# A change to a kernel

A Trainium2 kernel in Tile for eight cores. Each change is traced through the code before it is run; then its result is given, and at the end why.

## The inputs

From the reference program:

~~~python
kernel_name = 'mk_cond_resid_d4_seqx_r8_10d49c'
~~~

The reference program's inputs, by name, type and shape, before any split over the cores:

~~~text
x: bfloat16 [128, 32, 128]
cond_8: bfloat16 [128, 8]
L0_cond_skill_gate: bfloat16 [8, 128, 512]
L0_cond_skill_up: bfloat16 [8, 128, 512]
L0_cond_skill_down: bfloat16 [8, 512, 128]
L0_cond_shared_gate: bfloat16 [128, 512]
L0_cond_shared_up: bfloat16 [128, 512]
L0_cond_shared_down: bfloat16 [512, 128]
L1_cond_W_base: bfloat16 [128, 128]
L1_cond_b_base: bfloat16 [128]
L1_cond_As: bfloat16 [8, 16, 128]
L1_cond_Bs: bfloat16 [8, 128, 16]
L2_cond_weight: bfloat16 [8, 128, 128]
L2_cond_mask: bfloat16 [128, 128]
L2_cond_bias: bfloat16 [128]
L3_cond_W_up: bfloat16 [8, 256, 128]
L3_cond_b_up: bfloat16 [8, 256]
L3_cond_W_gate: bfloat16 [8, 256, 128]
L3_cond_b_gate: bfloat16 [8, 256]
L3_cond_W_down: bfloat16 [8, 128, 256]
L3_cond_b_down: bfloat16 [8, 128]
~~~

## The kernel

This version passes the check below.

~~~python
import concourse.bass as bass
from concourse.libnrt import CoreAddress, get_dma_mask_from_physical, logical_to_physical_core_id
from concourse import mybir
from concourse.dve_ops import TENSOR_MUL_SAT
BF = mybir.dt.bfloat16
F32 = mybir.dt.float32
AF = mybir.ActivationFunctionType
OP = mybir.AluOpType
AX = mybir.AxisListType
ET = mybir.EngineType
E, B = 8, 16
WD_ON_DVE = [0, 4, 10, 12, 14]
Z_ENGINE = "vavavpvvpvapvpvavpvappapavpvppvv"
ON_ACT = {'x2': [1, 0, 0, 0, 0], 'x3': [1, 1, 1, 1, 1], 'od': [1, 0, 1, 0, 1], 'mine': [1, 1, 1, 1, 1]}
BANKS = {'A': ['sel', 'pu', 'pu', 'sel', 'sel'], 'B': ['pu', 'pu', 'pu', 'pu', 'pu'], 'C': ['pg', 'pg', 'sel', 'pg', 'pg'], 'D': ['pg', 'pu', 'pu', 'pu', 'pu'], 'F': ['sel', 'sel', 'sel', 'sel', 'sel']}
GROUPS = [(0, 3), (3, 4), (7, 3), (10, 3), (13, 3)]
A8 = ("core_a", "core_b", "hbm")
def input_shard_spec():
    return {"x": (A8, None, None), "cond_8": (A8, None), "L3_cond_W_up": (A8, None, None),
            "L3_cond_W_gate": (A8, None, None), "L3_cond_W_down": (A8, None, None)}
def kernel(tc, ins, outs):
    nc = tc.nc
    with tc.sbuf_pool(name="sb", bufs=1) as sb, tc.sbuf_pool(name="wk", bufs=3) as wk, \
            tc.psum_pool(name="ps", bufs=1) as ps:
        body(tc, nc, ins, outs, sb, wk, ps)
def body(tc, nc, ins, outs, sb, wk, ps):
    pe, act, dve, pool, sp = nc.tensor, nc.scalar, nc.vector, nc.gpsimd, nc.sync
    def T(name, shape, dt=BF):
        return sb.tile(shape, dt, name=name)
    def P(name, shape, tag, dt=F32):
        return ps.tile(shape, dt, name=name, tag=tag, bufs={"pg": 3, "pu": 3, "sel": 2}[tag])
    def mm(out, lhsT, rhs, start=True, stop=True, **k):
        pe.matmul(out=out, lhsT=lhsT, rhs=rhs, start=start, stop=stop, **k)
    outer = tc.manual_schedule(engines={ET.PE, ET.SP})
    outer.__enter__()
    region = tc.manual_schedule(engines={ET.DVE, ET.Activation, ET.Pool})
    region.__enter__()
    cond = T("cond", [B, E])
    sp.dma_start(out=cond[:], in_=ins["cond_8"][:, :])
    x = T("x", [128, 4, 128])
    sp.dma_start(out=x[:], in_=ins["x"][:, :, :].rearrange("b (q j) d -> (b q) j d", j=4))
    act.preload_act_table(AF.Gelu_apprx_tanh)
    wb, as_, bs = T("wb", [128, 128]), T("as", [128, 128]), T("bs", [128, E, 16])
    gw, uw, dw = [], [], []
    for n in range(E + 1):
        gw.append(T(f"gw{n}", [128, 512]))
        uw.append(T(f"uw{n}", [128, 512]))
        dw.append(T(f"dw{n}", [128, 4, 128]))
    loads = {}
    def load_expert(n):
        g, u, d = [ins[f"L0_cond_shared_{k}"][:, :] if n == 0 else ins[f"L0_cond_skill_{k}"][n - 1] for k in ("gate", "up", "down")]
        loads["g", n] = sp.dma_start(out=gw[n][:], in_=g)
        loads["u", n] = sp.dma_start(out=uw[n][:], in_=u)
        sp.dma_start(out=dw[n][:], in_=d.rearrange("(p c) d -> p c d", c=4))
    w3u, w3g, w3d = T("w3u", [128, 2, 128]), T("w3g", [128, 2, 128]), T("w3d", [128, 256])
    w2, mk = T("w2", [128, 8, 128]), T("mk", [128, 128])
    sp.dma_start(out=w3u[:], in_=ins["L3_cond_W_up"][0].rearrange("(c h) d -> h c d", c=2))
    sp.dma_start(out=w3g[:], in_=ins["L3_cond_W_gate"][0].rearrange("(c h) d -> h c d", c=2))
    sp.dma_start(out=w3d[:], in_=ins["L3_cond_W_down"][0])
    sp.dma_start(out=bs[:], in_=ins["L1_cond_Bs"][:, :, :].rearrange("e o r -> o e r"))
    sp.dma_start(out=mk[:], in_=ins["L2_cond_mask"][:, :])
    bb, b2, bia = T("bb", [128, 1]), T("b2", [128, 1]), T("bia", [128, 640])
    dve.memset(bia[:], 0.0)
    load_expert(0)
    load_expert(1)
    for e in range(2, 4):
        load_expert(e)
    sp.dma_start(out=w2[:], in_=ins["L2_cond_weight"][:, :, :].rearrange("g (l o) t -> (g l) o t", l=16))
    for e in range(4, E + 1):
        load_expert(e)
    sp.dma_start(out=bb[:], in_=ins["L1_cond_b_base"][:].unsqueeze(1))
    sp.dma_start(out=b2[:], in_=ins["L2_cond_bias"][:].unsqueeze(1))
    sp.dma_start(out=bia[0:E, 0:256], in_=ins["L3_cond_b_up"][:, :])
    sp.dma_start(out=bia[0:E, 256:512], in_=ins["L3_cond_b_gate"][:, :])
    sp.dma_start(out=bia[0:E, 512:640], in_=ins["L3_cond_b_down"][:, :])
    wall, walld = T("wall", [128, 8, 512]), T("walld", [128, 8, 256])
    every = [T(f"every{g}", [16 * n, 8, 256]) for g, (_, n) in enumerate(GROUPS)]
    cctx = tc.collective(replica_groups=[list(range(8))], shared_outs=[wall[:], walld[:]] + [t[:] for t in every], sems=len(GROUPS) + 2)
    cc = cctx.__enter__()
    warm, ones = T("warm", [128, 128]), T("ones", [128, 512])
    od = [T(f"od{g}", [128, 96 + 16 * n]) for g, (_, n) in enumerate(GROUPS)]
    dve.memset(warm[:], 0.0)
    pwarm = P("pwarm", [128, 512], "sel")
    def keep_warm(n, out=pwarm):
        for _ in range(n):
            mm(out[:], warm[:], warm[:].unsqueeze(1).broadcast_to([128, 4, 128]))
    keep_warm(6)
    ident, identf = T("ident", [128, 128]), T("identf", [B, B], F32)
    pool.memset(ident[:], 0.0)
    pool.affine_select(out=ident[:], in_=ident[:], compare_op=OP.not_equal, fill=1.0, base=0, pattern=[[-1, 128]], channel_multiplier=1)
    tri = T("tri", [B, B])
    pool.memset(tri[:], 32.0)
    pool.affine_select(out=tri[:], in_=tri[:], compare_op=OP.is_ge, fill=0.0, base=0, pattern=[[1, B]], channel_multiplier=-1)
    iot = T("iot", [B, E], F32)
    pool.iota(iot[:], pattern=[[1, E]], base=0, channel_multiplier=0, allow_small_or_imprecise_dtypes=True)
    base = T("base", [1, E])
    pool.iota(base[:], pattern=[[512, E]], base=-32, channel_multiplier=0, allow_small_or_imprecise_dtypes=True)
    one, c32 = T("one", [1, B]), T("c32", [B, 1])
    pool.memset(one[:], 1.0)
    pool.memset(c32[:], 32.0)
    idw = T("idw", [B, 2, B], F32)
    for k in range(2):
        pool.tensor_scalar(out=idw[:, k], in0=ident[0:B, 0:B], scalar1=512.0 / (k + 1), scalar2=None, op0=OP.mult)
    pool.tensor_copy(out=identf[:], in_=ident[0:B, 0:B])
    xs = T("xs", [128, E, 512])
    pool.memset(xs[:, :, 0:32], 0.0)
    crep = T("crep", [B, E, 16])
    pool.tensor_copy(out=crep[:], in_=cond[:].unsqueeze(2).broadcast_to([B, E, 16]))
    pool.dma_start(out=wb[:], in_=ins["L1_cond_W_base"][:, :])
    pool.dma_start(out=as_[:], in_=ins["L1_cond_As"][:, :, :].rearrange("e r c -> (e r) c"))
    dl, ohtok = T("dl", [128, 16], F32), T("ohtok", [128, B, 32])
    dve.memset(ohtok[:], 0.0)
    dve.memset(ones[:], 1.0)
    for g, (_, n) in enumerate(GROUPS):
        dve.memset(od[g][:, 32 * n:], 0.0)
    dve.tensor_reduce(out=dl[:], in_=ident[:].rearrange("p (e l) -> p l e", e=E), axis=AX.X, op=OP.add)
    mx, mi = T("mx", [B, E]), T("mi", [B, E], mybir.dt.uint32)
    dve.max(out=mx[:], in_=cond[:])
    dve.max_index(out=mi[:], in_max=mx[:], in_values=cond[:])
    df, th, w12 = T("df", [B, 1], F32), T("th", [B, 1], F32), T("w12", [B, 2], F32)
    mif = T("mif", [B, 2], F32)
    dve.tensor_copy(out=mif[:], in_=mi[:, 0:2])
    dve.tensor_tensor(out=df[:], in0=mx[:, 0:1], in1=mx[:, 1:2], op=OP.subtract)
    oh = T("oh", [B, 2, E])
    dve.tensor_tensor(out=oh[:], in0=iot[:].unsqueeze(1).broadcast_to([B, 2, E]), in1=mif[:].unsqueeze(2).broadcast_to([B, 2, E]), op=OP.is_equal)
    act.activation(out=th[:], in_=df[:], func=AF.Tanh, scale=0.5)
    i16 = ident[0:B, 0:B]
    pcum = P("pcum", [B, E], "sel")
    mm(pcum[:], one[:], base[:], stop=False)
    mm(pcum[:], tri[:], oh[:, 0], start=False, stop=False)
    mm(pcum[:], tri[:], oh[:, 1], start=False)
    xt = T("xt", [128, 512])
    pxt = P("pxt", [128, 4, 128], "pg", BF)
    for j in range(4):
        pe.transpose(out=pxt[:, j], in_=x[:, j, :], identity=ident[:])
    pyc = P("pyc", [128, B], "pu")
    mm(pyc[:], crep[:].rearrange("b e l -> b (e l)"), i16)
    yc, yb, yc2 = T("yc", [128, B], F32), T("yb", [128, 16, B]), T("yc2", [128, B], F32)
    act.copy(out=xt[:].rearrange("p (q j) -> p j q", j=4), in_=pxt[:])
    act.copy(out=yc[:], in_=pyc[:])
    posf, junk = T("posf", [B, 2], F32), T("junk", [B, 2, E], F32)
    for k in range(2):
        dve.scalar_tensor_tensor(out=junk[:, k], in0=pcum[:], scalar=1.0, in1=oh[:, k], op0=OP.mult, op1=OP.mult, accum_out=posf[:, k:k + 1])
    prow = P("prow", [1, 72], "sel")
    mm(prow[:, 40:72], mif[:, 0:1], idw[:].rearrange("p k b -> p (k b)"))
    mm(prow[:, 32:40], c32[:], oh[:, 0], stop=False)
    mm(prow[:, 32:40], c32[:], oh[:, 1], start=False)
    for k in range(2):
        mm(prow[:, B * k:B * k + B], posf[:, k:k + 1], identf[:])
    dve.tensor_scalar(out=w12[:, 0:1], in0=th[:], scalar1=0.5, scalar2=0.5, op0=OP.mult, op1=OP.add)
    dve.tensor_scalar(out=w12[:, 1:2], in0=th[:], scalar1=-0.5, scalar2=0.5, op0=OP.mult, op1=OP.add)
    whl = T("whl", [B, 2, 2])
    dve.tensor_copy(out=whl[:, 0], in_=w12[:])
    dve.tensor_tensor(out=whl[:, 1], in0=w12[:], in1=whl[:, 0], op=OP.subtract)
    idx = T("idx", [1, 72], mybir.dt.int32)
    dve.tensor_copy(out=idx[:, 0:32], in_=prow[:, 0:32])
    dve.tensor_scalar(out=idx[:, 32:40], in0=prow[:, 32:40], scalar1=32.0, scalar2=None, op0=OP.max)
    dve.tensor_copy(out=idx[:, 40:72], in_=prow[:, 40:72])
    pw = P("pw", [128, 3, B], "sel")
    for k in range(2):
        for q in range(2):
            mm(pw[:, k], whl[:, q, k:k + 1].broadcast_to([B, 128]), i16, start=q == 0, stop=q == 1)
    mm(pw[0:E, 2], oh[:, 0], i16)
    p3 = P("p3", [128, 8, 128], "pu", BF)
    for c in range(2):
        pe.transpose(out=p3[:, c], in_=w3u[:, c], identity=ident[:])
        pe.transpose(out=p3[:, 2 + c], in_=w3g[:, c], identity=ident[:])
        pe.transpose(out=p3[:, 4 + c], in_=w3d[:, 128 * c:128 * c + 128], identity=ident[:])
    pe.transpose(out=p3[:, 6], in_=bs[:].rearrange("p e r -> p (e r)"), identity=ident[:])
    pe.transpose(out=p3[:, 7], in_=mk[:], identity=ident[:])
    mine3, mine3d, bsT, mkt = T("mine3", [128, 512]), T("mine3d", [128, 256]), T("bsT", [128, 128]), T("mkt", [128, 16, 8])
    act.copy(out=mine3[:], in_=p3[:, 0:4])
    act.copy(out=bsT[:], in_=p3[:, 6])
    def regs(engine, lo, hi, top):
        return nc.values_load_multi_w_load_instructions(idx[0:1, lo:hi], engines=[engine], min_val=0, max_val=top,
                                                        skip_runtime_bounds_check_because="slots and counts are computed above and bounded by 8 regions of 512 columns")[1]
    posv, posa, posp = regs(ET.DVE, 0, 32, 4064), regs(ET.Activation, 0, 32, 4064), regs(ET.Pool, 0, 32, 4064)
    region.__exit__(None, None, None)
    xsf = xs[:].rearrange("p e n -> p (e n)")
    moves = []
    for j in range(32):
        k, b = divmod(j, B)
        src = xt[:, 32 * b:32 * b + 32]
        n = (0, 2, 0, 1, 2, 0, 1, 2, 0, 0, 2)[j % 11]
        m = (dve.tensor_copy, act.copy, pool.tensor_copy)[n](out=xsf[:, bass.ds((posv, posa, posp)[n][j], 32)], in_=src)
        for o in moves:
            tc.declare_no_dep(m.ins, o.ins, reason="no two slots overlap")
        moves.append(m)
    region = tc.manual_schedule(engines={ET.DVE, ET.Activation, ET.Pool})
    region.__enter__()
    pool.tensor_tensor(out=wb[:], in0=wb[:], in1=ident[:], op=OP.add)
    pool.tensor_scalar(out=yc2[:], in0=yc[:], scalar1=2.0, scalar2=None, op0=OP.mult)
    pool.tensor_tensor(out=yb[:], in0=yc[:].unsqueeze(1).broadcast_to([128, 16, B]), in1=dl[:].unsqueeze(2).broadcast_to([128, 16, B]), op=OP.mult)
    bbf = T("bbf", [128, 2], F32)
    shp = {}
    def shapes(nm, et, eng):
        n = regs(et, 32, 40, 512)
        shp[nm] = [eng.shape_register(e) for e in range(E)]
        for h in range(2):
            eng.move_shape(shp[nm][4 * h:4 * h + 4], [[(1, v)] for v in n[4 * h:4 * h + 4]])
    shapes("pe", ET.PE, pe)
    dve.tensor_copy(out=mine3d[:], in_=p3[:, 4:6])
    dve.tensor_copy(out=mkt[:].rearrange("p l o -> p (l o)"), in_=p3[:, 7])
    shapes("dve", ET.DVE, dve)
    bsy = T("bsy", [128, B, 128])
    for q in range(4):
        pool.tensor_tensor(out=bsy[:, 4 * q:4 * q + 4], in0=bsT[:].unsqueeze(1).broadcast_to([128, 4, 128]),
                           in1=yc2[:, 4 * q:4 * q + 4].unsqueeze(2).broadcast_to([128, 4, 128]), op=OP.mult)
    cc.remote_dma_broadcast_einops(wall[:], mine3[:], remote_sem=cc.sems[-1], repeat="R p f -> S p R f")
    tc.add_manual_dep(cc.last_trigger.ins, loads["u", 3].ins.name, mybir.DependencyInfo(mybir.DependencyClass.Sync, mybir.DependencyReason.DATA), reason="weights that are used earlier come first")
    wk12, xb = T("wk12", [128, 2, B], F32), T("xb", [128, 512])
    m2t, lt = T("m2t", [128, B, 16, 8]), T("lt", [128, B, 128])
    pieces = {}
    def l_piece(q):
        p = pieces["l", q] = P("pl", [128, 4, 128], "sel")
        mm(p[:], wb[:], ident[:].unsqueeze(1).broadcast_to([128, 4, 128]), stop=False)
        mm(p[:], as_[:], bsy[:, 4 * q:4 * q + 4], start=False)
    def l_out(q):
        act.copy(out=lt[:, 4 * q:4 * q + 4], in_=pieces["l", q][:])
    def m2_piece(q):
        p = pieces["m", q] = P("psel", [128, 2, 16, B], "sel")
        for k in range(2):
            mm(p[:, k], w2[:, 2 * q + k, :], yb[:])
    def m2_out(q):
        dve.tensor_tensor(out=m2t[:, :, :, 2 * q:2 * q + 2].rearrange("p b l o -> p o l b"), in0=pieces["m", q][:],
                          in1=mkt[:, :, 2 * q:2 * q + 2].rearrange("p l o -> p o l").unsqueeze(3).broadcast_to([128, 2, 16, B]), op=OP.mult)
    wsu, wsd = [T(f"wsu{b}", [128, 512]) for b in range(B)], [T(f"wsd{b}", [128, 256]) for b in range(B)]
    ei = {}
    def ws_begin():
        cc.wait_inc(cc.sems[-1], 16, acquire=[wall[:]])
        ei[0], ei[1] = regs(ET.Pool, 40, 56, 3584), regs(ET.DVE, 40, 56, 3584)
    def wsd_begin():
        cc.wait_inc(cc.sems[-2], 16, acquire=[walld[:]])
        ei[2] = regs(ET.Pool, 56, 72, 1792)
    def ws(b):
        on_dve = b % 4 == 3
        (dve if on_dve else pool).tensor_copy(out=wsu[b][:], in_=wall[:].rearrange("p r f -> p (r f)")[:, bass.ds(ei[on_dve][b], 512)])
    def wsd_copy(b):
        on_dve = False
        (dve if on_dve else pool).tensor_copy(out=wsd[b][:], in_=walld[:].rearrange("p r f -> p (r f)")[:, bass.ds(ei[2 + on_dve][b], 256)])
    def send_d():
        cc.remote_dma_broadcast_einops(walld[:], mine3d[:], remote_sem=cc.sems[-2], repeat="R p f -> S p R f")
        tc.add_manual_dep(cc.last_trigger.ins, loads["g", E - 1].ins.name, mybir.DependencyInfo(mybir.DependencyClass.Sync, mybir.DependencyReason.DATA), reason="the experts' weights come first")
    ohs = T("ohs", [E, B])
    def small_out():
        act.copy(out=wk12[:], in_=pw[:, 0:2])
        act.copy(out=ohs[:], in_=pw[0:E, 2])
        pool.tensor_copy(out=ohtok[0:E], in_=ohs[:].unsqueeze(2).broadcast_to([E, B, 32]))
    def small_late():
        pool.tensor_copy(out=bbf[:, 0:1], in_=bb[:])
        pool.tensor_copy(out=bbf[:, 1:2], in_=b2[:])
    ys = T("ys", [128, E * 512])
    hx, py, pgs, pus, ges = {}, {}, {}, {}, {}
    def down(i):
        n, c = divmod(i, 4)
        if c == 0:
            py[n] = P("py", [128, 512], "sel")
            if n == 0:
                mm(py[0][:], ident[:], xt[:], stop=False)
        if n == 0:
            mm(py[0][:], dw[0][:, c, :], hx.pop(i)[:], start=False, stop=c == 3)
            return
        r = shp["pe"][n - 1]
        mm(py[n][:].shape_from_register(r), dw[n][:, c, :], hx.pop(i)[:].shape_from_register(r), start=c == 0, stop=c == 3)
    def y_out(n):
        if n == 0:
            act.copy(out=xb[:], in_=py[0][:])
            return
        d, a, y = shp["dve"][n - 1], shp["act"][n - 1], ys[:, 512 * (n - 1):512 * n]
        if n == E:
            dve.custom_op(TENSOR_MUL_SAT, out=y.shape_from_register(d), in0=ones[:].shape_from_register(d), in1=py[n][:].shape_from_register(d), s0=3.3e38, s1=-3.3e38)
        else:
            act.activation(out=y.shape_from_register(a), in_=py[n][:].shape_from_register(a), func=AF.Copy)
    def first(w, p, i):
        n, c = divmod(i, 4)
        if n == 0:
            return mm(p[:], w[0][:, c::4], xt[:])
        r = shp["pe"][n - 1]
        g = pe.matmul(out=p[:].shape_from_register(r), lhsT=w[n][:, c::4], rhs=xs[:, n - 1].shape_from_register(r), start=True, stop=True)
        if i == 4 and w is gw:
            for m in moves:
                tc.add_manual_dep(g.ins, m.ins.name, mybir.DependencyInfo(mybir.DependencyClass.Sync, mybir.DependencyReason.DATA), reason="all slots are filled")
    def gate(i):
        pgs[i] = P("pg", [128, 512], "pg")
        first(gw, pgs[i], i)
    def up(i):
        pus[i] = P("pu", [128, 512], "pu")
        first(uw, pus[i], i)
    def gelu(i):
        ges[i] = wk.tile([128, 512], BF, name="gx", bufs=10)
        if i < 4:
            act.activation(out=ges[i][:], in_=pgs.pop(i)[:], func=AF.Gelu_apprx_tanh)
        else:
            a = shp["act"][i // 4 - 1]
            act.activation(out=ges[i][:].shape_from_register(a), in_=pgs.pop(i)[:].shape_from_register(a), func=AF.Gelu_apprx_tanh)
        if i == 3:
            shapes("act", ET.Activation, act)
    def prod(i):
        hx[i] = wk.tile([128, 512], BF, name="hx", bufs=16)
        if i < 4:
            dve.tensor_tensor(out=hx[i][:], in0=ges.pop(i)[:], in1=pus.pop(i)[:], op=OP.mult)
        else:
            d = shp["dve"][i // 4 - 1]
            dve.custom_op(TENSOR_MUL_SAT, out=hx[i][:].shape_from_register(d), in0=ges.pop(i)[:].shape_from_register(d),
                          in1=pus.pop(i)[:].shape_from_register(d), s0=3.3e38, s1=-3.3e38)
    def ws_dve(q):
        if q == 0:
            ws_begin()
            for b in range(B):
                if b % 4 != 3:
                    ws(b)
            send_d()
            small_late()
        ws(4 * q + 3)
    kinds = {"g": gate, "u": up, "G": gelu, "H": prod, "d": down, "Y": y_out, "l": l_piece, "L": l_out, "m": m2_piece, "M": m2_out,
             "w": ws_dve, "s": lambda q: small_out()}
    script = ("g0 g1 g2 u0 G0 u1 G1 u2 H0 G2 g3 H1 g4 s0 u3 G3 g5 d0 H2 G4 G5 g6 u4 g7 H3 d1 G6 G7 g8 u5 d2 G8 H4 g9 H5 u6 g10 G9 d3 H6 G10 u7 g11 u8 l0 H7 Y0 H8 G11 "
              "g12 u9 L0 g13 u10 H9 m0 H10 g14 u11 G12 u12 M0 G13 l1 G14 H11 g15 g16 L1 H12 u13 g17 d4 H13 d5 u14 d6 u15 H14 G15 d7 u16 G16 m1 H15 G17 g18 H16 Y1 g19 "
              "u17 G18 u18 M1 l2 G19 H17 u19 L2 H18 m2 H19 M2 m3 g20 g21 g22 M3 u20 G20 u21 u22 G21 l3 G22 H20 g23 H21 g24 L3 g25 d8 H22 u23 d9 d10 u24 w0 d11 G23 "
              "u25 w1 G24 d12 d13 H23 G25 d14 g26 H24 d15 Y2 g27 G26 g28 H25 u26 G27 d16 u27 H26 G28 d17 g29 u28 H27 Y3 g30 d18 G29 g31 H28 u29 G30 d19 d20 H29 G31 "
              "u30 d21 g32 H30 Y4 g33 u31 g34 G32 d22 H31 d23 G33 u32 u33 G34 d24 H32 g35 d25 Y5 u34 H33 d26 G35 d27 H34 u35 d28 Y6 d29 H35 d30 d31 d32 w2 Y7 d33 d34 "
              "d35 w3 Y8")
    for w in script.split():
        kinds[w[0]](int(w[1:]))
    wsd_begin()
    act.preload_act_table(AF.Silu)
    n_g = len(GROUPS)
    ei[3] = regs(ET.DVE, 56, 72, 1792)
    z, x2, x3 = T("z", [128, B, 2, 32]), T("x2", [128, B, 32]), T("x3", [128, B, 32])
    s3, h3 = ([T(f"{m}{g}", [128, 2, 32 * n]) for g, (_, n) in enumerate(GROUPS)] for m in ("s3_", "h3_"))
    mine = [T(f"mine{g}", [16 * n, 256]) for g, (_, n) in enumerate(GROUPS)]
    def junk(n):
        keep_warm(n, P("junk_ps", [128, 512], "sel"))
    def scaled(i):
        b, k = divmod(i, 2)
        out, w, at = z[:, b, k], wk12[:, k, b:b + 1], B * k + b
        if Z_ENGINE[i] == "v":
            dve.tensor_scalar(out=out, in0=ys[:, bass.ds(posv[at], 32)], scalar1=w, scalar2=None, op0=OP.mult)
        elif Z_ENGINE[i] == "a":
            act.activation(out=out, in_=ys[:, bass.ds(posa[at], 32)], func=AF.Copy, scale=w)
        else:
            pool.tensor_tensor(out=out, in0=ys[:, bass.ds(posp[at], 32)], in1=w.broadcast_to([128, 32]), op=OP.mult)
    def wd(b):
        v = b in WD_ON_DVE
        (dve if v else pool).tensor_copy(out=wsd[b][:], in_=walld[:].rearrange("p r f -> p (r f)")[:, bass.ds(ei[2 + v][b], 256)])
    def add_bias(kind, g, out, in_, col):
        if ON_ACT[kind][g]:
            act.activation(out=out, in_=in_, func=AF.Identity, bias=bbf[:, col:col + 1])
        else:
            dve.tensor_scalar(out=out, in0=in_, scalar1=bbf[:, col:col + 1], scalar2=None, op0=OP.add)
    def copy(kind, g):
        return act.copy if ON_ACT[kind][g] else dve.tensor_copy
    class Tail:
        def __init__(self, g):
            self.g, (self.b0, self.n) = g, GROUPS[g]
            self.bs_ = range(self.b0, self.b0 + self.n)
            self.s = slice(self.b0, self.b0 + self.n)
            self.oh = ohtok[:, self.s].rearrange("p b n -> p (b n)")
        def bank(self, name, shape, w):
            return P(f"{name}_{self.g}", shape, BANKS[w][self.g])
        def bx(self):
            self.p2 = self.bank("p2", [128, self.n, 32], "A")
            for j, b in enumerate(self.bs_):
                mm(self.p2[:, j], lt[:, b], xb[:, 32 * b:32 * b + 32], start=j == 0, stop=False, skip_group_check=True)
        def bs(self):
            for j, b in enumerate(self.bs_):
                for k in range(2):
                    mm(self.p2[:, j], lt[:, b], z[:, b, k], start=False, stop=j == self.n - 1 and k == 1, skip_group_check=True)
        def x2(self):
            add_bias("x2", self.g, x2[:, self.s], self.p2[:], 0)
        def x3m(self):
            self.p3 = self.bank("p3", [128, self.n, 32], "B")
            mm(self.p3[:], ident[:], x2[:, self.s], stop=False, skip_group_check=True)
            for j, b in enumerate(self.bs_):
                mm(self.p3[:, j], m2t[:, b].rearrange("p l o -> p (l o)"), x2[:, b], start=False, stop=j == self.n - 1, skip_group_check=True)
        def x3(self):
            add_bias("x3", self.g, x3[:, self.s], self.p3[:], 1)
        def bias(self):
            self.pgu = self.bank("pgu", [128, 4, 128], "C")[:, :, 0:32 * self.n]
            for c in range(4):
                mm(self.pgu[:, c], bia[:, 128 * c:128 * c + 128], self.oh, start=c == 0, stop=False, skip_group_check=True)
        def up(self):
            for c in range(4):
                for j, b in enumerate(self.bs_):
                    mm(self.pgu[:, c, 32 * j:32 * j + 32], wsu[b][:, 128 * c:128 * c + 128], x3[:, b], start=False, stop=c == 3 and j == self.n - 1, skip_group_check=True)
        def silu(self):
            act.activation(out=s3[self.g][:], in_=self.pgu[:, 0:2], func=AF.Silu)
        def h(self):
            dve.tensor_tensor(out=h3[self.g][:], in0=s3[self.g][:], in1=self.pgu[:, 2:4], op=OP.mult)
        def down(self):
            self.pd = self.bank("pd", [128, self.n, 32], "D")
            mm(self.pd[:], ident[:], x3[:, self.s], start=True, stop=False, skip_group_check=True)
            mm(self.pd[:], bia[:, 512:640], self.oh, start=False, stop=False, skip_group_check=True)
            for j, b in enumerate(self.bs_):
                for c in range(2):
                    mm(self.pd[:, j], wsd[b][:, 128 * c:128 * c + 128], h3[self.g][:, c, 32 * j:32 * j + 32], start=False, stop=j == self.n - 1 and c == 1, skip_group_check=True)
        def od(self):
            copy("od", self.g)(out=od[self.g][:, 0:32 * self.n].rearrange("p (t m) -> p t m", t=2), in_=self.pd[:].rearrange("p b (n t) -> p t (b n)", t=2))
        def pf(self):
            m = 16 * self.n
            self.pf_ = self.bank("pf", [96, 256], "F")
            for t in range(2):
                mm(self.pf_[:, 128 * t:128 * t + 128], od[self.g][:, m * t:m * t + 96], ident[:])
        def mine(self):
            copy("mine", self.g)(out=mine[self.g][:], in_=self.pf_[0:16 * self.n])
    tails = [Tail(g) for g in range(n_g)]
    script = ("junk:2 bx:0 wd:1 bx:1 bias:0 wd:2 bx:2 z:4 bias:1 z:0 z:6 z:5 z:1 bx:3 z:2 bias:3 z:11 z:3 z:7 z:13 z:9 z:10 z:12 z:8 bs:0 z:19 z:14 z:20 z:16 z:15 "
              "bs:1 z:17 z:18 x2:0 z:25 z:21 z:27 z:22 bs:2 z:23 x2:1 z:24 x3m:0 z:26 bx:4 wd:0 wd:5 x2:2 x3m:1 x3:0 bs:3 z:31 z:28 wd:4 x3m:2 x3:1 z:29 z:30 up:0 "
              "x2:3 wd:6 x3:2 up:1 wd:10 silu:0 wd:12 wd:9 wd:14 bs:4 wd:3 h:0 x3m:3 silu:1 bias:2 x2:4 wd:7 x3:3 up:2 h:1 down:0 wd:11 silu:2 x3m:4 wd:13 down:1 "
              "od:0 x3:4 h:2 wd:8 up:3 od:1 pf:0 wd:15 bias:4 silu:3 pf:1 mine:0 up:4 h:3 mine:1 down:2 silu:4 down:3 od:2 h:4 pf:2 od:3 down:4 mine:2 pf:3 od:4 "
              "mine:3 pf:4 mine:4")
    for w in script.split():
        f, g = w.split(":")
        if f in ("z", "wd", "junk"):
            {"z": scaled, "wd": wd, "junk": junk}[f](int(g))
        else:
            getattr(tails[int(g)], f)()
    region.__exit__(None, None, None)
    outer.__exit__(None, None, None)
    o = outs[0][:, :, :].rearrange("(r b) (n t) d -> b n r (t d)", r=8, t=2)
    for arm in tc.SwitchCoreId([ET.Pool, ET.SP], n=128):
        chip = arm.logical - arm.logical % 8
        phys = [logical_to_physical_core_id(chip + r, arm.node_id_4) for r in range(8)]
        me, peer = phys[arm.logical % 8], CoreAddress.from_physical(phys[0])
        mask = get_dma_mask_from_physical(me, phys[0])
        for g in range(n_g):
            if arm.logical % 8 == 0:
                pool.tensor_copy(out=every[g][:, 0], in_=mine[g][:])
                continue
            cc.remote_dma(every[g][:, arm.logical % 8], mine[g][:], remote_sem=cc.sems[g], pid=peer.pnc, routing_id=peer.rid, dma_engine_mask=mask)
        if arm.logical % 8 == 0:
            total = sum(bin(get_dma_mask_from_physical(p, phys[0])).count("1") for p in phys[1:])
            for g, (b0, n) in enumerate(GROUPS):
                cc.wait_inc(cc.sems[g], total, acquire=[every[g][:]])
                for lo, hi in ((0, n),) if n < 4 else ((0, 2), (2, n)):
                    sp.dma_start(out=o[b0 + lo:b0 + hi].rearrange("b n r f -> (b n) r f"), in_=every[g][16 * lo:16 * hi])
    cctx.__exit__(None, None, None)
~~~

## The check

Each version is built for the chip and then run in the instruction-level simulator with its race detector on. The run must end, and the outputs must be finite and agree with the reference within bounds. A version can fail by a data race, a semaphore race, a deadlock, NaN or inf, wrong values, a read of memory that it has not written, or a refusal by the build. The simulator fills memory that was never written with NaN and refuses most reads of bytes that still belong to an earlier tile. Tile gives a tile its slot at its first write; tiles of one tag take their slots in the order in which the code first writes them, while other ready work may be reordered; a deadlock over slots is found when the kernel is built.

## Change 1, to the kernel above

~~~diff
--- before.py
+++ after.py
@@ -11,7 +11,7 @@
 E, B = 8, 16
 WD_ON_DVE = [0, 4, 10, 12, 14]
 Z_ENGINE = "vavavpvvpvapvpvavpvappapavpvppvv"
-ON_ACT = {'x2': [1, 0, 0, 0, 0], 'x3': [1, 1, 1, 1, 1], 'od': [1, 0, 1, 0, 1], 'mine': [1, 1, 1, 1, 1]}
+ON_ACT = {'x2': [1, 0, 0, 0, 0], 'x3': [1, 1, 1, 1, 1], 'od': [1, 0, 1, 0, 1], 'mine': [1, 0, 1, 1, 1]}
 BANKS = {'A': ['sel', 'pu', 'pu', 'sel', 'sel'], 'B': ['pu', 'pu', 'pu', 'pu', 'pu'], 'C': ['pg', 'pg', 'sel', 'pg', 'pg'], 'D': ['pg', 'pu', 'pu', 'pu', 'pu'], 'F': ['sel', 'sel', 'sel', 'sel', 'sel']}
 GROUPS = [(0, 3), (3, 4), (7, 3), (10, 3), (13, 3)]
 A8 = ("core_a", "core_b", "hbm")
@@ -404,11 +404,11 @@
         def mine(self):
             copy("mine", self.g)(out=mine[self.g][:], in_=self.pf_[0:16 * self.n])
     tails = [Tail(g) for g in range(n_g)]
-    script = ("junk:2 bx:0 wd:1 bx:1 bias:0 wd:2 bx:2 z:4 bias:1 z:0 z:6 z:5 z:1 bx:3 z:2 bias:3 z:11 z:3 z:7 z:13 z:9 z:10 z:12 z:8 bs:0 z:19 z:14 z:20 z:16 z:15 "
-              "bs:1 z:17 z:18 x2:0 z:25 z:21 z:27 z:22 bs:2 z:23 x2:1 z:24 x3m:0 z:26 bx:4 wd:0 wd:5 x2:2 x3m:1 x3:0 bs:3 z:31 z:28 wd:4 x3m:2 x3:1 z:29 z:30 up:0 "
-              "x2:3 wd:6 x3:2 up:1 wd:10 silu:0 wd:12 wd:9 wd:14 bs:4 wd:3 h:0 x3m:3 silu:1 bias:2 x2:4 wd:7 x3:3 up:2 h:1 down:0 wd:11 silu:2 x3m:4 wd:13 down:1 "
-              "od:0 x3:4 h:2 wd:8 up:3 od:1 pf:0 wd:15 bias:4 silu:3 pf:1 mine:0 up:4 h:3 mine:1 down:2 silu:4 down:3 od:2 h:4 pf:2 od:3 down:4 mine:2 pf:3 od:4 "
-              "mine:3 pf:4 mine:4")
+    script = ("bx:0 wd:1 bx:1 bias:0 wd:5 bias:1 z:4 z:0 bx:2 z:6 z:5 z:1 bx:3 z:2 bias:3 z:11 z:3 z:7 z:13 junk:2 z:9 z:10 z:12 z:8 bs:0 z:19 z:14 z:20 z:16 z:15 "
+              "bs:1 z:17 z:18 x2:0 z:25 z:21 z:27 z:22 bs:2 z:23 x2:1 z:24 x3m:0 z:26 bx:4 wd:0 z:28 x2:2 x3m:1 x3:0 z:29 bs:3 z:31 wd:6 wd:4 x3m:2 x3:1 z:30 up:0 "
+              "x2:3 wd:2 x3:2 bs:4 wd:10 up:1 silu:0 wd:12 wd:3 wd:14 x2:4 wd:9 x3m:3 h:0 bias:2 silu:1 wd:7 x3m:4 x3:3 up:2 h:1 wd:11 x3:4 down:0 silu:2 wd:13 up:3 "
+              "od:0 down:1 wd:8 h:2 silu:3 pf:0 wd:15 bias:4 od:1 mine:0 up:4 h:3 pf:1 down:2 silu:4 mine:1 down:3 od:2 h:4 pf:2 od:3 down:4 mine:2 pf:3 od:4 mine:3 "
+              "pf:4 mine:4")
     for w in script.split():
         f, g = w.split(":")
         if f in ("z", "wd", "junk"):
~~~

### Trace

1. The diff, in order.
   - `ON_ACT['mine'][1]` goes from 1 to 0, so the copy of `pf_1` (PSUM, tag "sel") to `mine[1]` (SBUF, [64,256]) moves from ScalarE to VectorE.
   - The tail script is reordered. `junk:2` moves from first place to behind `bx:3`, `bias:3` and several z. `bias:1` moves ahead of `bx:2`. Various `wd`, `z`, `bs:4`, `x2:4`, `x3m:4`, `x3:4`, `up:3`, `down:1`, `od`, `pf` and `mine` entries shift. The tags touched are "sel" (2 slots), "pg" (3) and "pu" (3).

2. Hunk one, legality. `copy("mine", 1)` becomes `dve.tensor_copy(out=mine[1][:], in_=self.pf_[0:64])`. VectorE may read PSUM at any dtype, and the output is bf16 in SBUF. `pf_` has 96 partitions, of which 64 are read, and `pf` writes both 128-column halves. The send in `cc.remote_dma(every[g]..., mine[g][:])` reads the same tile, so the dependency moves with the writer. Nothing fails here.

3. Hunk two, is any piece lost? The `wd` entries are 1, 5, 0, 6, 4, 2, 10, 12, 3, 14, 9, 7, 11, 13, 8, 15: all sixteen. The z entries number 32. `bs:0` needs z 0 to 5, and 4, 0, 5, 1, 2, 3 all precede it. `bs:4` needs z 26 to 31: `z:30` precedes it, and so do the rest. `down:0` reads `wsd[0..2]`: wd 0, 1 and 2 come earlier. Producers precede consumers in these cases.

4. How order and slots bind. `outer = tc.manual_schedule(engines={ET.PE, ET.SP})` stays open until after the tail, so TensorE instructions keep code order. `P` gives "sel" two slots, and a slot returns only when all accessors of its tile are done. Tiles of one tag are first written in code order.

5. "sel" first writes in the new tail, by hand.
   - Before the tail, the last "sel" tile is `py[8]`, read by `Y8`. Its reader precedes the tail and depends on nothing in it.
   - `bx:0`: `BANKS['A'][0]` is 'sel', so `p2_0` takes one slot.
   - `bx:1` and `bx:2` are 'pu'; `bias:0`, `bias:1` and `bias:3` are 'pg'.
   - `bx:3`: `BANKS['A'][3]` is 'sel', so `p2_3` takes the second slot.
   - `junk:2`: `keep_warm(n, P("junk_ps", [128, 512], "sel"))` needs a third slot.

6. Could `p2_0` be free by then? Its accessors are the matmuls of `bx:0`, those of `bs:0` (`mm(self.p2[:, j], lt[:, b], z[:, b, k], start=False, ...)`), and the read in `x2:0`. The script reads `... bx:3 z:2 bias:3 z:11 z:3 z:7 z:13 junk:2 z:9 z:10 z:12 z:8 bs:0 ... x2:0`. Both `bs:0` and `x2:0` follow `junk:2`. `bs:0` is TensorE work queued behind the junk matmuls, and `x2:0` reads what `bs:0` writes. `p2_0` cannot be released before junk runs.

7. Could `p2_3` be free? Its last accessors are `bs:3` and `x2:3`, later still. So junk waits for a release, which waits on `bs:0`, which waits in TensorE order for junk. This is a cycle, independent of timing.

8. Does the old order meet it too? There `junk:2` came first. `junk_ps` has no reader, so it is released after its two matmuls; `p2_0` and `p2_3` then fill both slots and `bx:4` waits for `x2:0`, which lies earlier. No cycle arises there.

9. Could junk borrow another bank? The tag limits are 3+3+2, and each tile of 2 KiB or less per partition is padded to a bank. That is 8 banks, all that PSUM has, as the Trainium skill's page on PSUM gives it. The tag is fixed at "sel" in any case.

10. Remaining tags, briefly. "pu": `p2_1`, `p2_2`, then `x3m:0`; `x3m:1` follows `x2:1`, `x3m:2` follows `x2:2`, `x3m:3` follows `x3:0`, and `x3m:4` follows `x3:1`. "pg": `bias:0`, `bias:1`, `bias:3`, then `down:0` after `h:0`, and `bias:4` after `h:1`. Later "sel": `bx:4` follows `x2:0`, `bias:2` follows `x2:3`, `pf:0` follows `x2:4`, and `pf:1` follows `h:2`. These close.

11. Weighing: the DVE move and the other reorderings hold up. The `junk:2` position asks for a third "sel" tile while two open accumulations hold both slots and finish only behind it on TensorE. That is certain on every schedule and should be met as a slot deadlock while the kernel is built, before any value is computed.

Verdict before the run: it deadlocks (chance of passing: 3 in 100).

### Result

The version deadlocked.

~~~text
concourse.bass_interp.DeadlockException: Deadlock detected!
Tile junk_ps_1264 (needed by I-1265, InstMatmult from kernel.py::33) is waiting for a slot of tag 'sel' of pool 'ps' (bufs=2); all of that tag's slots are held by p2_0_1220, p2_3_1250.
If the tiles on a line above must be live at the same time, raise bufs= for their tag or give some of them another tag.
Core 0, ins I-1266, InstMatmult from kernel.py::33 deadlocked waiting for instruction I-1265, InstMatmult from kernel.py::33 to start in instruction I-1266
Core 0, ins I-1271, InstMatmult from kernel.py::33 deadlocked waiting for instruction I-1266, InstMatmult from kernel.py::33 to start in instruction I-1271
Core 0, ins I-1276, InstMatmult from kernel.py::33 deadlocked waiting for instruction I-1272, InstMatmult from concourse/kernels/
~~~

## Trying a fix

Steps 5 to 7 found this fault. The message's junk_ps_1264, first written by I-1265, is step 5's third "sel" tile; p2_0_1220 and p2_3_1250 are the holders of bufs=2. I-1266 and I-1271 merely queue behind it. The message is cut at I-1276.

~~~diff
--- before.py
+++ after.py
@@ -331,5 +331,5 @@
     mine = [T(f"mine{g}", [16 * n, 256]) for g, (_, n) in enumerate(GROUPS)]
     def junk(n):
-        keep_warm(n, P("junk_ps", [128, 512], "sel"))
+        keep_warm(n, P("junk_ps", [128, 512], "pu"))
     def scaled(i):
         b, k = divmod(i, 2)
~~~

At `junk:2` only `p2_1` and `p2_2` hold "pu", so `junk_ps` gets the third slot once the last `prod` reads are done, and gives it back after its two matmuls, before `x3m:0`. The new order stays whole and the total stays 8 banks. A recount of all three tags and of the z and wd producers closes. The remaining risk is a hidden fault in the reordering or in the VectorE copy of `mine[1]`, which seems small. Chance of passing: 92 in 100.

The patched version passed the check.

The run confirms that a "pu" slot breaks the slot cycle and that the new script order and `'mine': [1, 0, 1, 1, 1]` pass together; neither was tested alone, and the patched version was not run on a chip. The patch cures the fault for the check. It gives up no part of the change, only the idle third "pu" slot between `junk:2` and `x3m:0`. By the code, moving `junk:2` ahead of `bx:3` would also serve.

## Why change 1 failed

The deciding rule is the code's slot count and TensorE order together with Tile's slot rule: a tile waits for a slot of its own tag, so when all slots of the tag are held, its first write must not stand, on an engine kept in code order, ahead of the work that every release of a slot needs. Before the change, `junk:2` stood ahead of `bx:0` and `bx:3`. Its slot came from an earlier `py` tile whose reader precedes the tail, and it returned after two matmuls.

On a chip. The build stops while the instructions are being ordered, so no program exists and nothing reaches a chip.

The trace in hindsight. Steps 5 to 7 decided it, and they hold.

Recounted, the sixteen `wd`, the thirty-two z entries and the 3+3+2 slots agree. Step 9 takes the tag as fixed at "sel". That describes the failing version; it does not bind a repair, since at `junk:2` one of the three "pu" slots is free.

Step 10 leaves some tiles unlisted, such as `down:1` to `down:4` in "pu" and `pf:2` to `pf:4` in "sel". The patched version keeps the whole new order and the move of `mine[1]` to VectorE, so steps 2, 3 and 10 are settled as far as the check goes.

To carry over. When a hand-ordered script moves a step that takes a fresh PSUM tile, count the tiles of that tag still open at the new place. If they fill all its slots, see whether at least one can be released without work that comes later on the engine kept in code order. A warm-up tile with no reader needs a slot like any other.
